# A change to a kernel

A Trainium2 kernel in raw Bass. Each change is traced through the code before it is run; then its result is given, and at the end why.

## The inputs

From the reference program:

~~~python
kernel_name = 'mk_recurrent_d1_jaxref_r8_e7a584'
_drawn_inputs = setup_inputs
def setup_inputs(seed: int=0):
    np.random.seed(seed)
    _w = jnp.asarray
    def _L0_attn_setup():
        import jax, jax.numpy as jnp
        import numpy as np
        DIM = 512
        N_HEADS = 32
        HEAD_DIM = DIM // N_HEADS
        key = jax.random.key(seed)
        k0, k1, k2, k3, k4 = jax.random.split(key, 5)
        B, T = (2, 256)
        x = jax.random.normal(k0, (B, T, DIM), dtype=jnp.float32)
        s = 1.0 / np.sqrt(DIM)
        wq = jax.random.normal(k1, (DIM, DIM), dtype=jnp.float32) * s
        wk = jax.random.normal(k2, (DIM, HEAD_DIM), dtype=jnp.float32) * s
        wv = jax.random.normal(k3, (DIM, HEAD_DIM), dtype=jnp.float32) * s
        wo = jax.random.normal(k4, (DIM, DIM), dtype=jnp.float32) * s
        return {'x': x, 'wq': wq, 'wk': wk, 'wv': wv, 'wo': wo}
    _L0_attn_in = _L0_attn_setup()
    def _L0_ffn_setup():
        import jax, jax.numpy as jnp
        import numpy as np
        THRESHOLD = 3.0
        def _ste_quant_rows(a):
            scale = jnp.max(jnp.abs(a), axis=-1, keepdims=True) / 127.0
            scale = jnp.maximum(scale, 1e-08)
            q = jnp.clip(jnp.round(a / scale), -127.0, 127.0) * scale
            return a + jax.lax.stop_gradient(q - a)
        def _linear8bit(x, W, b):
            col_max = jnp.max(jnp.abs(x), axis=tuple(range(x.ndim - 1)))
            outlier = col_max > THRESHOLD
            x_in = jnp.where(outlier, 0.0, x)
            x_out = jnp.where(outlier, x, 0.0)
            y = _ste_quant_rows(x_in) @ _ste_quant_rows(W).T
            y = y + x_out @ W.T + b
            return y
        key = jax.random.key(seed)
        k1, k2, k3, k4, k5 = jax.random.split(key, 5)
        dim1, dim2 = (512, 2048)
        x = jax.random.normal(k1, (4, 256, dim1), dtype=jnp.float32)
        W1 = jax.random.normal(k2, (dim2, dim1), dtype=jnp.float32) * 0.02
        b1 = jax.random.normal(k3, (dim2,), dtype=jnp.float32) * 0.01
        W2 = jax.random.normal(k4, (dim1, dim2), dtype=jnp.float32) * 0.02
        b2 = jax.random.normal(k5, (dim1,), dtype=jnp.float32) * 0.01
        return {'x': x, 'W1': W1, 'b1': b1, 'W2': W2, 'b2': b2}
    _L0_ffn_in = _L0_ffn_setup()
    _d = {'L0_attn_x': _L0_attn_in['x'], 'L0_attn_wq': _L0_attn_in['wq'], 'L0_attn_wk': _L0_attn_in['wk'], 'L0_attn_wv': _L0_attn_in['wv'], 'L0_attn_wo': _L0_attn_in['wo'], 'L0_ffn_W1': _L0_ffn_in['W1'], 'L0_ffn_b1': _L0_ffn_in['b1'], 'L0_ffn_W2': _L0_ffn_in['W2'], 'L0_ffn_b2': _L0_ffn_in['b2']}
    _x0 = _d['L0_attn_x']
    _d['L0_attn_x'] = jax.random.normal(jax.random.fold_in(jax.random.key(seed), 1), (4, 512, 512), dtype=_x0.dtype)
    del _x0
    return _d
def setup_inputs(seed=0):
    import zlib
    import numpy as np
    out = dict(_drawn_inputs(seed))
    spreads = {}
    factors = {'L0_ffn_b1': 64.0, 'L0_ffn_b2': 62.185}
    for name, (base, spread) in spreads.items():
        noise = np.random.default_rng([zlib.crc32(name.encode()), seed]).standard_normal(out[name].shape)
        drawn = base * np.exp(spread * noise) if base else spread * noise
        out[name] = jnp.asarray(drawn.astype(out[name].dtype))
    for name, factor in factors.items():
        out[name] = (out[name] * factor).astype(out[name].dtype)
    return out
~~~

## The kernel

This version passes the check below. Parts that the changes do not touch are left out, as marked.

~~~python
from contextlib import ExitStack
import concourse.bass as bass
from concourse import mybir
ALU = mybir.AluOpType
ACT = mybir.ActivationFunctionType
AX_X = mybir.AxisListType.X
F32 = mybir.dt.float32
F32R = mybir.dt.float32r
BF16 = mybir.dt.bfloat16
P = 128
BANK = 512
LN_EPS = 1e-5
THRESHOLD = 3.0
QMAX = 127.0
SCALE_MIN = 1e-8
MAGIC = 12582912.0
SPARE, RUN, STEP = 100, 5, 2.0 ** 25
def block_layernorm_attention_ffn(nc, x, wq, wk, wv, wo, W1, b1, W2, b2, out):
    B, T, D = x.shape
    HD = wk.shape[1]
    H = D // HD
    F = W1.shape[0]
    N = B * T
    KT = D // P
    NT = N // P
    QT = T // P
    FT = F // P
    HPF = P // HD
    U = B * KT
# ... lines 30 to 32 left out
    out_rows = out.rearrange("b t d -> (b t) d")
    xn_d = nc.dram_tensor("xn_scratch", (N, D), F32, kind="Internal").ap()
    xe_d = nc.dram_tensor("xe_scratch", (N, D), F32, kind="Internal").ap()
# ... lines 36 to 38 left out
    w2t_d = nc.dram_tensor("w2t_scratch", (FT, P, D), F32, kind="Internal").ap()
    with ExitStack() as whole:
        def sem(name):
            return whole.enter_context(nc.semaphore(name))
        def sb_in(ctx):
            return lambda name, shape, dt=F32: ctx.enter_context(nc.sbuf_tensor(name, shape, dt))
# ... lines 45 to 61 stand in the diff
        wol = sa("wol", [P, KT, D], F32R)
        km = sa("km", [P, B, 2, T], F32R)
        ks = sa("ks", [P, B, 2, T], F32R)
        vones = sa("vones", [P, B, QT, 2 * HD])
        stack = [sa("stack0", [P, NPAIR, T], F32R)]
        later_q = sa("later_q", [P, P])
        def fill_spare(i):
            spare = slice(6 * HD, P)
            return nc.gpsimd.tensor_copy(stack[i][spare, :, :].rearrange("r h (j k) -> r (h j) k", k=P),
                                         later_q[spare, :].rearrange("r (o k) -> r o k", o=1)
# ... lines 72 to 84 stand in the diff
        wo_in = xa[:, 0:KT, :]
        kvf, kvh, kvl = ob[:, 0, :], ob[:, 1, :], w1t_0[:, :]
        bnst = sp_("bnst", [P, NT, 6])
        mv = sp_("mv", [P, NT, 2])
        ve = sp_("ve", [P, NT])
        sd = sp_("sd", [P, NT])
        rstd = sp_("rstd", [P, NT])
        nt_ = sp_("newton", [P, NT])
# ... lines 93 to 152 left out
        with nc.Block() as block:
# ... lines 154 to 186 left out
            def _(pool):
# ... lines 188 to 192 left out
                nc.gpsimd.memset(wkvh[:, :, 6 * HD:7 * HD].bitcast(F32), 0.0).then_inc(s_wkvz, 1)
                nc.gpsimd.memset(wkvl[:, :, 6 * HD:7 * HD].bitcast(F32), 0.0).then_inc(s_wkvz, 1)
# ... lines 195 to 204 left out
                for n, lo, size, v in bands:
# ... lines 206 to 209 left out
                                                 fill=0.0, base=lo + size - 1, pattern=[[0, 1]],
                                                 channel_multiplier=-1))
# ... lines 212 to 218 stand in the diff
                    step(nc.gpsimd.memset(tile[:, :], 0.0))
# ... lines 220 to 229 left out
                for g in range(B):
# ... lines 231 to 233 left out
                    for p in range(2):
                        nc.gpsimd.tensor_tensor(ks[:, g, p, :], km[:, g, p, :].bitcast(F32),
                                                cols[:, 4 + p:5 + p].broadcast_to([P, T]), ALU.add).then_inc(s_ks, 1)
# ... lines 237 to 387 left out
            def _(pe):
# ... lines 389 to 402 left out
                for kind, g, k in a_order:
                    xh, xl = xth[g % 2], xtl[g % 2]
                    dst = bank((kind, g, k))
# ... lines 406 to 444 left out
                    if kind == "b1":
                        pe.wait_ge(s_wload["b1"], 16)
                        nc.tensor.transpose(dst[:, 0:FT], b1_in[:, :], ident[0:FT, 0:FT]).then_inc(s_pa, 1)
                    if kind == "magic":
                        pe.wait_ge(s_magc, 1)
                        for c in range(KT):
                            last = nc.tensor.matmul(dst[:, P * c:P * (c + 1)], ones_b[:, :], diag[:, c, :],
# ... lines 452 to 454 left out
        stack += [sa(f"stack{i}", [P, NPAIR, T], F32R) for i in (1, 2)]
        NP_ = NPAIR * sum(T - P * k for k in range(QT))
        probs = [sa(f"probs{p}", [P, NP_]) for p in range(2)]
# ... lines 458 to 470 stand in the diff
        w1_rec = sa("w1_rec", [P, 2])
        xs = sa("xs", [P, 3])
        MAXB, STB, PVB, MISCB = (0, 1, 2), (3, 4, 5), 6, 7
        NMAX, NST = len(MAXB), len(STB)
# ... lines 475 to 477 left out
        BANKS = [(0, 0, 1), (0, 1, 1), (0, 2, 1), (0, 3, 1), (1, 0, 1), (1, 1, 1), (1, 2, 1), (1, 3, 1),
                 (2, 0, 2), (2, 2, 2), (3, 0, 4)]
        NB = len(BANKS)
        KT_END = [4, 8, 10, 11]
        GROUPS = [(0, 1), (2, 3)]
        NG = len(GROUPS)
        s_sm = [sem(f"stack_maxima{i}") for i in range(3)]
# ... lines 485 to 488 left out
        s_exp = sem("exp_done")
        s_msk = sem("probs_masked")
        s_pv = sem("pv_done")
# ... lines 492 to 500 left out
        s_obs = [sem(f"projected_stored{i}") for i in range(2)]
        s_obt = sem("projected_tail_stored")
        s_xl = sem("xn_tile_loaded")
        s_xm = sem("x_inliers_ready")
# ... lines 505 to 507 left out
        s_xes = sem("x_quantized_stored")
# ... lines 509 to 511 left out
        s_tt = sem("tail_rows_transposed")
        s_w1n = [sem(f"w1_loaded{i}") for i in range(2)]
# ... lines 514 to 519 stand in the diff
        MAX_AT = 3
        STEPS = CH * (U + 3) + LAG
# ... lines 522 to 524 left out
        XLOAD_AT, XMASK_AT, XSCALE_AT, XROUND_AT, XBACK_AT, XSTORE_AT = -1, 15, 21, 25, 26, 30
# ... lines 526 to 535 left out
        def unit_at(g, at):
            t = g - CH - LAG - at
            return t // CH if t % CH == 0 and 0 <= t < CH * U else -1
        def maximized(g, after):
            t = g - after
            return t // CH - 1 if t > 0 and t % CH == 0 and t // CH <= U else -1
        def projected(g, after=0):
# ... lines 543 to 546 left out
                    return (b, *table[t])
            return (-1, -1, -1)
# ... lines 549 to 554 stand in the diff
        def tail_tile(g, after=0):
            i, r = divmod(g - after - CH * U - 1, TAIL_STEP)
            return i if r == 0 and 0 <= i < EARLY else -1
        misc = []
        for g in range(STEPS):
            if maximized(g, MAX_AT) >= 0:
                misc.append(("m", maximized(g, MAX_AT), 0))
# ... lines 562 to 567 left out
        def pv_count(u, p, group):
            return NG * (2 * u + p) + group + 1
# ... lines 570 to 573 left out
        with nc.Block() as block:
            def evict(act, b, j):
# ... lines 576 to 578 left out
                if i >= 2 and i not in TAIL_OUT:
                    act.wait_ge(s_obs[i % 2], 16 * min(i // 2, (NT - QT) // 2))
                nc.scalar.copy(projected_rows(i), ps[:, bank_of(("o", b, j)), :]).then_inc(s_ob, 1)
            def quantize_x(dve, i, part):
                if part == 0:
# ... lines 584 to 586 left out
                    nc.vector.tensor_reduce(xs[:, 0:1], xm[:, :], AX_X, ALU.max,
                                            apply_absolute_value=True).then_inc(s_xst, 1)
# ... lines 589 to 601 left out
            def _(sp):
                def queries(u):
                    if u >= 3:
                        sp.wait_ge(s_st, 2 * NB * (u - 2))
                    stack_queries(sp, u)
                def maxima(u):
# ... lines 608 to 610 left out
                    sp.dma_start(stack[u % 3][6 * HD:6 * HD + 4, :, :].bitcast(F32),
                                 mhl[:, :].bitcast(F32)).then_inc(s_sm[u % 3], 16)
                queries(1)
                queries(2)
                for g in range(STEPS):
# ... lines 616 to 620 left out
                    u = unit_at(g, XSTORE_AT)
                    if u >= 0:
                        sp.wait_ge(s_xe, u + 1)
                        sp.dma_start(xe_d[P * u:P * (u + 1), :], xm[:, :]).then_inc(s_xes, 16)
                    i = tail_tile(g, -5)
                    if i >= 0:
                        sp.wait_ge(s_xes, 16 * (i + 1))
# ... lines 628 to 636 stand in the diff
                    if maximized(g, MAX_AT + 2) >= 0:
                        maxima(maximized(g, MAX_AT + 2))
                    b, j, k = projected(g, 2)
                    if b >= 0 and k == KT - 1:
                        n = QT * b + j
                        sp.wait_ge(s_ob, n + 1)
# ... lines 643 to 649 stand in the diff
                    fill_spare(i).then_inc(s_z, 1)
                    pool.wait_ge(s_z, i + 1)
                for g in range(STEPS):
                    u = unit_at(g, XMASK_AT)
                    if u >= 0:
                        pool.wait_ge(s_xl, 16 * (u + 1))
                        if u:
                            pool.wait_ge(s_xes, 16 * u)
                        nc.gpsimd.tensor_tensor(xm[:, :], xi[:, :], inlier_row[:, :],
                                                ALU.mult).then_inc(s_xm, 1)
                    u = unit_at(g, XROUND_AT)
                    if u >= 0:
                        pool.wait_ge(s_xt, u + 1)
                        nc.gpsimd.tensor_tensor(xm[:, :], xm[:, :], magic_row[:, :],
                                                ALU.subtract).then_inc(s_xr, 1)
                    if unit_at(g, W1_ROUND_AT) == U - 1:
                        pool.wait_ge(s_w1m, 1)
                        nc.gpsimd.tensor_tensor(w1t_0[:, :], w1t_0[:, :], magic_row[:, :],
                                                ALU.subtract).then_inc(s_w1r, 1)
# ... lines 669 to 692 left out
            def _(act):
                for g in range(STEPS):
                    u, s_ = scored(g)
                    if 0 <= u < U and s_ < 2 * NB:
# ... lines 697 to 701 left out
                        if u:
                            act.wait_ge(s_pv, pv_count(u - 1, p, group_of(kt)))
                        o = P_OFF[kt] + h0 * w
                        nc.scalar.activation(probs[p][:, o:o + nh * w], ps[:, STB[n % NST], 0:nh * w],
                                             ACT.Exp).then_inc(s_exp, 1)
# ... lines 707 to 711 left out
                    u = unit_at(g, XBACK_AT)
# ... lines 713 to 715 left out
                    if maximized(g, MAX_AT + 1) >= 0:
                        u = maximized(g, MAX_AT + 1)
                        n = misc_at[("m", u, 0)]
                        act.wait_ge(s_mf, n + 1)
# ... lines 720 to 725 stand in the diff
                    i = tail_tile(g, 1)
                    if i >= 0:
                        act.wait_ge(s_tt, i + 1)
                        nc.scalar.copy(big_h[:, :, P * i:P * (i + 1)],
                                       ps[:, MAXB[i % NMAX], :].rearrange("p (k t) -> p k t", k=KT)).then_inc(s_xh, 1)
            @block.vector
            def _(dve):
# ... lines 733 to 738 left out
                def normalize(u, part):
                    if part == 0:
                        dve.wait_ge(s_pv, pv_count(u, 0, NG - 1))
# ... lines 742 to 745 left out
                    if part == 1:
                        dve.wait_ge(s_pv, pv_count(u, 1, NG - 1))
# ... lines 748 to 759 left out
                for g in range(STEPS):
                    if g < CH * U:
# ... lines 762 to 767 left out
                        if m == 3:
                            src = bank.rearrange("p (s a k) -> p s a k", s=2, a=2)
                            dst = mine[:, QT:QT + 2, :].rearrange("p s (a h) -> p s a h", a=2)[:, :, :, hp]
                        else:
# ... lines 772 to 774 left out
                            dst = mine[:, qt, :].rearrange("p (a h) -> p a h", a=2)[:, p0:p0 + npar, hp]
# ... lines 776 to 787 left out
                    if i >= 0:
                        dve.wait_ge(s_xh, i + 1)
                        nc.vector.tensor_tensor(big_l[:, :, P * i:P * (i + 1)],
                                                ps[:, MAXB[i % NMAX], :].rearrange("p (k t) -> p k t", k=KT),
                                                big_h[:, :, P * i:P * (i + 1)].bitcast(F32),
                                                ALU.subtract).then_inc(s_xlo, 1)
                    if unit_at(g, W1_SCALE_AT) == U - 1:
                        dve.wait_ge(s_w1n[0], 16)
                        nc.vector.tensor_reduce(w1_rec[:, 0:1], xi[:, :], AX_X, ALU.max,
                                                apply_absolute_value=True).then_inc(s_w1st, 1)
                        dve.wait_ge(s_w1st, 1)
                        nc.vector.tensor_scalar(w1_scale[:, 0:1], w1_rec[:, 0:1], 1.0 / QMAX, SCALE_MIN, ALU.mult,
                                                ALU.max).then_inc(s_w1st, 1)
                        dve.wait_ge(s_w1st, 2)
                        nc.vector.reciprocal(w1_rec[:, 1:2], w1_scale[:, 0:1]).then_inc(s_w1st, 1)
                        dve.wait_ge(s_w1st, 3)
# ... lines 804 to 809 stand in the diff
                        if u >= 2:
# ... lines 811 to 814 left out
                        nc.vector.tensor_tensor(row_hl[:, u % 2, :, 1, :], whole, high, ALU.subtract).then_inc(s_rl, 1)
            @block.tensor
            def _(pe):
                def max_piece(u, c):
# ... lines 819 to 827 left out
                    for qt, own, p0, npar in PIECES[m]:
# ... lines 829 to 831 left out
                        if m == 1:
                            dst = bank.rearrange("p (a k) -> p a k", a=2)[:, :, keys]
                        else:
                            dst = bank[:, o:o + npar * w].rearrange("p (a k) -> p a k", a=npar)
# ... lines 836 to 873 left out
                def project(b, j, k):
                    dst = ps[:, bank_of(("o", b, j)), :]
# ... lines 876 to 887 left out
                def maxima(u):
                    pe.wait_ge(s_rl, u + 1)
                    dst = misc_bank(("m", u, 0))
# ... lines 891 to 895 left out
                for g in range(STEPS):
# ... lines 897 to 909 left out
                    if i >= 0:
                        pe.wait_ge(s_tr[i % 2], 16 * (i // 2 + 1))
                        if i < NMAX:
                            pe.wait_ge(s_red, CH * U)
                        else:
                            pe.wait_ge(s_xlo, i - NMAX + 1)
                        for k in range(KT):
# ... lines 917 to 952 stand in the diff
        s_he = sem("h_evicted")
        s_hst = [sem(f"h_stored{i}") for i in range(2)]
        s_cm = sem("feature_max_step")
        s_c2 = sem("feature_magic_ready")
# ... lines 957 to 972 stand in the diff
        with nc.Block() as block:
# ... lines 974 to 978 left out
            def h_tile(f):
                return hs[f % 2][:, :] if f < SPILL else h_on[:, f - SPILL, :]
# ... lines 981 to 1002 stand in the diff
                    j, part = divmod(f, KT)
                    sp.wait_ge(s_w2ev, f + 1)
                    sp.dma_start(w2t_d[KT * part:KT * (part + 1), :, P * j:P * (j + 1)].rearrange("q p o -> p q o"),
                                 w2e[f % 2][:, :].rearrange("p (q o) -> p q o", q=KT)).then_inc(s_w2st_d[f % 2], 16)
                    if part == KT - 1 and j + 1 < KT:
                        sp.dma_start(w2n[:, :], W2[P * (j + 1):P * (j + 2), :]).then_inc(s_w2n, 16)
                    if f < SPILL:
                        sp.wait_ge(s_he, NC * (f + 1))
                        sp.dma_start(h_d[f, :, :], hs[f % 2][:, :]).then_inc(s_hst[f % 2], 16)
                for i in range(2):
                    sp.wait_ge(s_w2st_d[i], 16 * FT // 2)
                    sp.wait_ge(s_hst[i], 16 * ((SPILL + 1 - i) // 2))
            @block.gpsimd
            def _(pool):
                nc.gpsimd.memset(absmax[:, :], 0.0).then_inc(s_acc, 1)
                def round_w1(f):
                    pool.wait_ge(s_w1m, f + 1)
                    nc.gpsimd.tensor_tensor(w1t[f % 2][:, :], w1t[f % 2][:, :], magic_row[:, :],
                                            ALU.subtract).then_inc(s_w1r, 1)
# ... lines 1022 to 1025 left out
            def _(act):
                def high_w1(f):
                    n = aux_at[("w1", f)]
                    act.wait_ge(s_aux, n + 1)
                    if f >= 2:
                        act.wait_ge(s_hb, NC * (f - 1))
                    nc.scalar.copy(w1h[f % 2][:, :, :].rearrange("p k f -> p (k f)"),
                                   ps[:, 4 + n % 4, :]).then_inc(s_w1hi, 1)
                def high_x(i):
                    n = aux_at[("x", i)]
# ... lines 1036 to 1053 stand in the diff
                        nc.scalar.activation(h_tile(f)[:, BANK * c:BANK * (c + 1)], ps[:, c, :], ACT.Identity,
                                             bias=b1_col[:, f:f + 1], scale=w1_scale[:, f:f + 1]).then_inc(s_he, 1)
                        if c == (0 if f == FT - 1 else 1) and f:
                            abs_h(act, f - 1)
                        if c == 2 and f + 1 < FT:
                            high_w1(f + 1)
# ... lines 1060 to 1067 left out
            def _(dve):
                def scale_w1(f):
                    dve.wait_ge(s_w1n[f % 2], 16 * (f // 2 + 1))
                    nc.vector.tensor_reduce(cst[:, 0:1], w1n[f % 2][:, :], AX_X, ALU.max,
                                            apply_absolute_value=True).then_inc(s_w1st, 1)
                    dve.wait_ge(s_w1st, 3 * f + 1)
                    nc.vector.tensor_scalar(w1_scale[:, f:f + 1], cst[:, 0:1], 1.0 / QMAX, SCALE_MIN, ALU.mult,
                                            ALU.max).then_inc(s_w1st, 1)
# ... lines 1076 to 1082 stand in the diff
                def low_w1(f):
                    n = aux_at[("w1", f)]
                    dve.wait_ge(s_w1hi, f + 1)
                    nc.vector.tensor_tensor(w1l[f % 2][:, :, :].rearrange("p k f -> p (k f)"), ps[:, 4 + n % 4, :],
                                            w1h[f % 2][:, :, :].rearrange("p k f -> p (k f)").bitcast(F32),
                                            ALU.subtract).then_inc(s_w1lo, 1)
                def low_x(i):
                    n = aux_at[("x", i)]
                    dve.wait_ge(s_xh, i + 1)
                    nc.vector.tensor_tensor(big_l[:, :, P * i:P * (i + 1)],
                                            ps[:, 4 + n % 4, :].rearrange("p (k t) -> p k t", k=KT),
                                            big_h[:, :, P * i:P * (i + 1)].bitcast(F32),
# ... lines 1095 to 1107 stand in the diff
                    dve.wait_ge(s_he, NC * (f + 1))
                    nc.vector.tensor_reduce(inl2[:, f:f + 1], h_tile(f), AX_X, ALU.max,
                                            apply_absolute_value=True).then_inc(s_cm, 1)
                    dve.wait_ge(s_cm, f + 1)
                    nc.vector.tensor_scalar(magic2[:, f:f + 1], inl2[:, f:f + 1], THRESHOLD, MAGIC, ALU.is_le,
                                            ALU.mult).then_inc(s_c2, 1)
                    nc.vector.tensor_scalar(inl2[:, f:f + 1], inl2[:, f:f + 1], THRESHOLD, None,
                                            ALU.is_le).then_inc(s_c2, 1)
                def accumulate_max(f):
# ... lines 1117 to 1134 stand in the diff
                    if f:
                        accumulate_max(f - 1)
                f = FT - 1
                for c in range(NC):
                    dve.wait_ge(s_he, NC * f + c + 1)
                    nc.vector.tensor_reduce(cmax[:, c:c + 1], h_tile(f)[:, BANK * c:BANK * (c + 1)], AX_X,
                                            ALU.max, apply_absolute_value=True).then_inc(s_cm, 1)
                dve.wait_ge(s_cm, f + NC)
                nc.vector.tensor_reduce(inl2[:, f:f + 1], cmax[:, :], AX_X, ALU.max).then_inc(s_cm, 1)
                dve.wait_ge(s_cm, f + NC + 1)
                nc.vector.tensor_scalar(magic2[:, f:f + 1], inl2[:, f:f + 1], THRESHOLD, MAGIC, ALU.is_le,
                                        ALU.mult).then_inc(s_c2, 1)
# ... lines 1147 to 1155 left out
            def _(pe):
                def aux_bank(use):
                    n = aux_at[use]
                    if n >= 4:
                        kind, i = aux[n - 4]
                        pe.wait_ge({"x": s_xlo, "w1": s_w1lo, "w2": s_w2ev}[kind], i + 1)
                    return ps[:, 4 + n % 4, :]
                def transpose_x(i):
                    dst = aux_bank(("x", i))
                    pe.wait_ge(s_xel[(i - EARLY) % 2], 16 * ((i - EARLY) // 2 + 1))
                    for k in range(KT):
                        last = nc.tensor.transpose(dst[:, P * k:P * (k + 1)], xe[(i - EARLY) % 2][:, P * k:P * (k + 1)],
                                                   ident[:, :])
                    last.then_inc(s_aux, 1)
                def transpose_w1(f):
                    dst = aux_bank(("w1", f))
                    pe.wait_ge(s_w1r, f + 1)
                    for k in range(KT):
                        last = nc.tensor.transpose(dst[:, P * k:P * (k + 1)], w1t[f % 2][:, P * k:P * (k + 1)],
                                                   ident[:, :])
                    last.then_inc(s_aux, 1)
                def transpose_w2(f):
                    j, part = divmod(f, KT)
                    dst = aux_bank(("w2", f))
                    pe.wait_ge(s_w2s, j + 1)
                    for q in range(KT):
# ... lines 1182 to 1195 stand in the diff
                            pe.wait_ge(s_xlo, QT * (c + 1))
                        if f:
                            pe.wait_ge(s_he, NC * (f - 1) + c + 1)
                        t = slice(BANK * c, BANK * (c + 1))
                        dst = ps[:, c, :]
                        for k in range(KT):
                            nc.tensor.matmul(dst, w1h[f % 2][:, k, :], big_h[:, k, t], start=(k == 0), stop=False)
                            nc.tensor.matmul(dst, w1h[f % 2][:, k, :], big_l[:, k, t], start=False, stop=False)
# ... lines 1204 to 1206 left out
                for kind, i in aux[-4:]:
                    pe.wait_ge({"x": s_xlo, "w1": s_w1lo, "w2": s_w2ev}[kind], i + 1)
# ... lines 1209 to 1217 left out
        HALF = N // 2
# ... lines 1219 to 1236 left out
        HT = HALF // P
        ab4 = absmax[:, :].rearrange("p (i d) -> p i d", i=4)
        yb = [ab4[:, i, :] for i in range(4)] + [yb2[:, i, :] for i in range(4)]
# ... lines 1240 to 1263 left out
        s_sol = [sem(f"attended_loaded{i}") for i in range(LB)]
        s_late = [sem(f"late_rows_loaded{i}") for i in range(HT)]
        s_gz = sem("gated")
        s_z = sem("residual_added")
        s_out = [sem(f"out_stored{i}") for i in range(HT)]
        BIAS_BY_DVE = (HT + 1, HT + 3, HT + 5, HT + 6, HT + 7)
        TOGETHER, AHEAD = 3, 1
        def partners(i):
            if i < HT:
                return sob[i % LB][:, :], xb[i % LB][:, :]
            return h_on[:, i - HT, 0:D], h_on[:, i - HT, D:2 * D]
        def round_multiplied(engine, m):
            hf, kk = divmod(m, FT)
            if kk == FT - 1:
                engine.wait_ge(s_sum, HT * (hf + 1))
            else:
                engine.wait_ge(s_mm, (FT - 1) * hf + kk + 1)
        with nc.Block() as block:
            @block.sync
            def _(sp):
# ... lines 1284 to 1294 left out
                def load_last(i):
                    if LB <= i < HT:
                        sp.wait_ge(s_z, i - LB + 1)
                    if i == HT:
                        sp.wait_ge(s_q1, FT + ON)
                    loaded = s_sol[i % LB] if i < HT else s_late[i - HT]
                    so_to, x_to = partners(i)
                    sp.dma_start(so_to, so_d[P * i:P * (i + 1), :]).then_inc(loaded, 16)
                    sp.dma_start(x_to, x_rows[P * i:P * (i + 1), :]).then_inc(loaded, 16)
                def store(i):
                    sp.wait_ge(s_z, i + 1)
                    sp.dma_start(out_rows[P * i:P * (i + 1), :], yb[i % HT]).then_inc(s_out[i % HT], 16)
                load_w2(0)
                load_w2(1)
                load_h(0)
                load_h(1)
                sp.dma_start(b2_row[:, :], b2.rearrange("(o n) -> o n", o=1).broadcast_to([P, D])).then_inc(s_b2, 16)
                for i in range(2):
                    sp.wait_ge(s_obs[i], 16 * (NT // 2 - 1))
                for i in range(LB):
                    load_last(i)
                for m in range(M2):
# ... lines 1317 to 1321 left out
                    if 0 <= i < HT:
                        store(i)
                        if i + LB < HT:
                            load_last(i + LB)
                    if FT + ON <= m:
                        for i in range(HT + (m - FT - ON) * HT // SPILL, HT + (m - FT - ON + 1) * HT // SPILL):
                            load_last(i)
                for i in range(HT, NT):
                    store(i)
                for i in range(HT):
                    sp.wait_ge(s_out[i], 16 * NT // HT)
            @block.gpsimd
            def _(pool):
                pool.wait_ge(s_b2, 16)
                def bias(i):
                    pool.wait_ge(s_y1, i + 1)
                    nc.gpsimd.tensor_tensor(yb[i % HT], yb[i % HT], b2_row[:, :], ALU.add).then_inc(s_y2, 1)
                def residual(i):
                    pool.wait_ge(s_gz, i + 1)
                    nc.gpsimd.tensor_tensor(yb[i % HT], yb[i % HT], partners(i)[1],
# ... lines 1342 to 1350 left out
            def _(act):
                def silu(i):
# ... lines 1353 to 1357 left out
                    nc.scalar.activation(yb[i % HT], yb[i % HT], ACT.Silu).then_inc(s_g, 1)
# ... lines 1359 to 1380 left out
            def _(dve):
# ... lines 1382 to 1398 left out
                def quantize_h(m):
# ... lines 1400 to 1410 left out
                    nc.vector.tensor_tensor(hq[m % 2][:, :], src, rec_row[:, t], ALU.mult).then_inc(s_q1, 1)
                    dve.wait_ge(s_q1, m + 1)
                    nc.vector.tensor_scalar(hq[m % 2][:, :], hq[m % 2][:, :], magic2[:, f:f + 1],
                                            magic2[:, f:f + 1], ALU.add, ALU.subtract).then_inc(s_q2, 1)
                def low_w2(m):
                    dve.wait_ge(s_v3, m + 1)
                    nc.vector.tensor_tensor(w2l[m % RB], w2f[m % 2], w2h[m % RB].bitcast(F32),
                                            ALU.subtract).then_inc(s_v4, 1)
                def low_h(m):
                    dve.wait_ge(s_q3, m + 1)
                    nc.vector.tensor_tensor(hql[m % RB], hq[m % 2][:, :], hqh[m % RB].bitcast(F32),
                                            ALU.subtract).then_inc(s_q4, 1)
                def take(i):
                    if i == 0:
                        dve.wait_ge(s_rr, NC + 1)
                    dve.wait_ge(s_sum, i + 1)
                    if i >= HT:
                        dve.wait_ge(s_out[i % HT], 16)
                    nc.vector.scalar_tensor_tensor(out=yb[i % HT], in0=ps[:, i % HT, :],
                                                   scalar=h_scale[:, i:i + 1], in1=w2_row[:, :],
                                                   op0=ALU.mult, op1=ALU.mult).then_inc(s_y1, 1)
                def add_bias(i):
                    dve.wait_ge(s_y1, i + 1)
                    nc.vector.tensor_tensor(yb[i % HT], yb[i % HT], b2_row[:, :], ALU.add).then_inc(s_y3, 1)
                def gate(i):
                    dve.wait_ge(s_g, i + 1)
                    if i < HT:
                        dve.wait_ge(s_sol[i % LB], 32 * (i // LB + 1))
                    else:
                        dve.wait_ge(s_late[i - HT], 32)
                    nc.vector.tensor_tensor(yb[i % HT], yb[i % HT], partners(i)[0],
                                            ALU.mult).then_inc(s_gz, 1)
# ... lines 1443 to 1445 left out
                dve.wait_ge(s_rr, NC // 2)
# ... lines 1447 to 1449 left out
                dve.wait_ge(s_rr, NC)
# ... lines 1451 to 1519 left out
def kernel(**inputs):
# ... lines 1521 to 1526 left out
    for name in _INS:
        a = _np.ascontiguousarray(inputs[name])
        arrays[f"in_{name}_dram"] = a
        args.append(nc.dram_tensor(f"in_{name}_dram", a.shape, _mybir.dt.from_np(a.dtype), kind="ExternalInput").ap())
    for i, (shape, dtype) in enumerate(_OUTS):
        dt = _mybir.dt.from_np(_np.dtype(dtype))
        args.append(nc.dram_tensor(f"out_{i}_dram", shape, dt, kind="ExternalOutput").ap())
# ... lines 1534 to 1537 left out
~~~

## The check

Each version is built for the chip and then run in the instruction-level simulator with its race detector on. The run must end, and the outputs must be finite and agree with the reference within bounds. A version can fail by a data race, a semaphore race, a deadlock, NaN or inf, wrong values, a read of memory that it has not written, or a refusal by the build. The simulator fills memory that was never written with NaN and refuses most reads of bytes that still belong to an earlier tile. The race detector takes semaphore waits and drains, with what follows from them, as order. Queue order serves between TensorE's matmuls and transposes, except in the row-tile case below; on another engine it does not order a compute instruction's write after an earlier compute instruction's read, whatever the distance. It also counts as data races, when nothing orders them, two engines on one PSUM bank and 32-partition quadrant, reads included; two matmuls from different row tiles of one tiling mode into one bank and quadrant; and two Pool instructions in which different Q7 cores both read or both write the same 16 partitions, the cores being counted from each operand's start partition. A wait on an engine's compute instruction covers its earlier compute instructions. Most reads of SBUF or PSUM bytes last written under another tensor's name are refused, padding included.

## Change 1, to the kernel above

~~~diff
--- before.py
+++ after.py
@@ -45,17 +45,19 @@
         sb = sb_in(whole)
         ps = whole.enter_context(nc.psum_tensor("ps", [P, 8, BANK], F32))
         ident = sb("ident", [P, P])
-        ident_b = sb("ident_b", [P, P], BF16)
-        ones_b = sb("ones_b", [P, P], BF16)
-        ones_f = sb("ones_f", [P, P])
         magic_row = sb("magic_row", [P, D])
         inlier_row = sb("inlier_row", [P, D])
         b1_col = sb("b1_col", [P, FT])
         big_h = sb("big_h", [P, KT, N], F32R)
         big_l = sb("big_l", [P, KT, N], F32R)
         w1_scale = sb("w1_scale", [P, FT])
+        w2_scale = sb("w2_scale", [P, KT])
+        cst = sb("cst", [P, 4])
         ob = sb("projected_rows", [P, 2, D])
         w1t_0 = sb("w1t_first", [P, D])
+        w1h_0 = sb("w1_high_first", [P, KT, P], F32R)
+        w1l_0 = sb("w1_low_first", [P, KT, P], F32R)
+        flat = [w[:, :, :].rearrange("p k f -> p (k f)") for w in (w1h_0, w1l_0)]
         attn_ctx = ExitStack()
         sa = sb_in(attn_ctx)
         woh = sa("woh", [P, KT, D], F32R)
@@ -72,13 +74,14 @@
                                          .broadcast_to([P - 6 * HD, NPAIR * QT, P]))
         prep = ExitStack()
         sp_ = sb_in(prep)
+        ident_b = sp_("ident_b", [P, P], BF16)
+        ones_b = sp_("ones_b", [P, P], BF16)
         xa = sp_("xa", [P, 2 * QT, D])
         wk_in = sp_("wk_in", [P, KT, HD])
         wv_in = sp_("wv_in", [P, KT, HD])
         wqh = sp_("wqh", [P, KT, D], F32R)
         wql = sp_("wql", [P, KT, D], F32R)
-        wkvh = sp_("wkvh", [P, KT, P], F32R)
-        wkvl = sp_("wkvl", [P, KT, P], F32R)
+        wkvh, wkvl = w1h_0, w1l_0
         xth = [sp_(f"xth{i}", [P, KT, BANK], F32R) for i in range(2)]
         xtl = [sp_(f"xtl{i}", [P, KT, BANK], F32R) for i in range(2)]
         wq_in = [ob[:, 0, :], ob[:, 1, :], w1t_0[:, :], magic_row[:, :]]
@@ -212,7 +215,6 @@
                     step(nc.gpsimd.tensor_tensor(cols[:, n:n + 1], cols[:, n:n + 1], band[:, :], ALU.add))
                 nc.gpsimd.memset(vones[:, :, :, :], 1.0).then_inc(s_const, 1)
                 nc.gpsimd.memset(ones_b[:, :], 1.0)
-                nc.gpsimd.memset(ones_f[:, :], 1.0)
                 pool.wait_ge(s_const, 1)
                 nc.gpsimd.tensor_copy(ident_b[:, :], ident[:, :]).then_inc(s_const, 1)
                 def steps_along(tile, values):
@@ -458,13 +460,13 @@
         P_OFF = [NPAIR * sum(T - P * j for j in range(k)) for k in range(QT)]
         rowmax = sa("rowmax", [P, 2, QT + 2, HPF])
         row_hl = sa("row_hl", [P, 2, QT, 2, HPF])
-        mhl = sa("mhl", [2 * HPF, T], F32R)
         ta = sa("ta", [P, T // 32, 32])
         tb = sa("tb", [P, T // 32, 32])
         rec = sa("rec", [P, 2, T // 32])
         def attended(part, u):
             b, f = divmod(u, KT)
             return part[:, f, T * b:T * (b + 1)]
+        mhl = flat[1][0:2 * HPF, :]
         xi = sa("xi", [P, D])
         xm = sa("xm", [P, D])
         tail_rows = sa("tail_rows", [P, 2, D])
@@ -514,6 +516,12 @@
         s_w1st = sem("w1_scale_step")
         s_w1m = sem("w1_scaled")
         s_w1r = sem("w1_rounded")
+        s_w2p = sem("first_w2_loaded")
+        s_w2st = sem("w2_scale_step")
+        s_xel = [sem(f"xe_loaded{i}") for i in range(QT)]
+        s_w1t = sem("first_w1_transposed")
+        s_w1hi = sem("w1_high")
+        s_w1lo = sem("w1_low")
         s_xh = sem("xe_high")
         s_xlo = sem("xe_low")
         LAG = 11
@@ -549,6 +557,8 @@
         EARLY = NT - QT
         TAIL_STEP = 2
         W1_LOAD_AT, W1_SCALE_AT, W1_ROUND_AT = 21, 30, 31
+        W2_LOAD_AT, W2_SCALE_AT = 28, 38
+        W1_TURN_AT, W1_HIGH_AT, W1_LOW_AT = 36, 37, 37
         TAIL_OUT = (NT - QT, NT - QT + 1)
         def projected_rows(i):
             return tail_rows[:, i % 2, :] if i in TAIL_OUT else ob[:, i % 2, :]
@@ -628,9 +638,16 @@
                         if i >= 2:
                             sp.wait_ge(s_tt, i - 1)
                         sp.dma_start(tail_rows[:, i % 2, :], xe_d[P * i:P * (i + 1), :]).then_inc(s_tr[i % 2], 16)
+                    if unit_at(g, XSTORE_AT + 1) == U - 1:
+                        sp.wait_ge(s_xm, NT)
+                        sp.wait_ge(s_xes, 16 * (EARLY + 1))
+                        sp.dma_start(inlier_row[:, :], xe_d[P * EARLY:P * (EARLY + 1), :]).then_inc(s_xel[0], 16)
                     if unit_at(g, W1_LOAD_AT) == U - 1:
                         sp.wait_ge(s_xt, NT)
                         sp.dma_start(xi[:, :], W1[0:P, :]).then_inc(s_w1n[0], 16)
+                    if unit_at(g, W2_LOAD_AT) == U - 1:
+                        sp.wait_ge(s_pv, pv_count(U - 1, 0, NG - 1))
+                        sp.dma_start(probs[0][:, 0:F], W2[0:P, :]).then_inc(s_w2p, 16)
                     u = unit_at(g, 2 * NB + 1)
                     if 0 <= u < U - 3:
                         queries(u + 3)
@@ -643,7 +660,6 @@
                         sp.dma_start(so_d[P * n:P * (n + 1), :], projected_rows(n)
                                      ).then_inc(s_obt if n in TAIL_OUT else s_obs[n % 2], 16)
                 sp.wait_ge(s_xes, 16 * NT)
-                sp.wait_ge(s_obt, 16 * len(TAIL_OUT))
             @block.gpsimd
             def _(pool):
                 for i in (1, 2):
@@ -720,6 +736,9 @@
                         if u:
                             act.wait_ge(s_sm[(u - 1) % 3], 16 * ((u - 1) // 3 + 1))
                         nc.scalar.copy(mhl[:, :], ps[0:2 * HPF, MISCB, :]).then_inc(s_mh, 1)
+                    if unit_at(g, W1_HIGH_AT) == U - 1:
+                        act.wait_ge(s_w1t, 1)
+                        nc.scalar.copy(flat[0], ps[:, STB[0], :]).then_inc(s_w1hi, 1)
                     b, j, k = projected(g, 1)
                     if b >= 0 and k == KT - 1:
                         evict(act, b, j)
@@ -804,6 +823,20 @@
                         nc.vector.scalar_tensor_tensor(out=w1t_0[:, :], in0=xi[:, :], scalar=w1_rec[:, 1:2],
                                                        in1=magic_row[:, :], op0=ALU.mult,
                                                        op1=ALU.add).then_inc(s_w1m, 1)
+                    if unit_at(g, W2_SCALE_AT) == U - 1:
+                        dve.wait_ge(s_w2p, 16)
+                        nc.vector.tensor_reduce(cst[:, 2:3], probs[0][:, 0:F], AX_X, ALU.max,
+                                                apply_absolute_value=True).then_inc(s_w2st, 1)
+                        dve.wait_ge(s_w2st, 1)
+                        nc.vector.tensor_scalar(w2_scale[:, 0:1], cst[:, 2:3], 1.0 / QMAX, SCALE_MIN, ALU.mult,
+                                                ALU.max).then_inc(s_w2st, 1)
+                        dve.wait_ge(s_w2st, 2)
+                        nc.vector.reciprocal(cst[:, 3:4], w2_scale[:, 0:1]).then_inc(s_w2st, 1)
+                    if unit_at(g, W1_LOW_AT) == U - 1:
+                        dve.wait_ge(s_w1hi, 1)
+                        dve.wait_ge(s_sm[(U - 1) % 3], 16 * ((U - 1) // 3 + 1))
+                        nc.vector.tensor_tensor(flat[1], ps[:, STB[0], :], flat[0].bitcast(F32),
+                                                ALU.subtract).then_inc(s_w1lo, 1)
                     if maximized(g, 0) >= 0:
                         u = maximized(g, 0)
                         whole, high = rowmax[:, u % 2, 0:QT, :], row_hl[:, u % 2, :, 0, :]
@@ -917,36 +950,37 @@
                             last = nc.tensor.transpose(ps[:, MAXB[i % NMAX], P * k:P * (k + 1)],
                                                        tail_rows[:, i % 2, P * k:P * (k + 1)], ident[:, :])
                         last.then_inc(s_tt, 1)
+                    if unit_at(g, W1_TURN_AT) == U - 1:
+                        pe.wait_ge(s_w1r, 1)
+                        pe.wait_ge(s_exp, 2 * NB * U)
+                        for k in range(KT):
+                            last = nc.tensor.transpose(ps[:, STB[0], P * k:P * (k + 1)], w1t_0[:, P * k:P * (k + 1)],
+                                                       ident[:, :])
+                        last.then_inc(s_w1t, 1)
         attn_ctx.close()
         ffn = ExitStack()
         sf = sb_in(ffn)
         ON = FT - SPILL
         h_on = sf("h_on", [P, ON, N])
         absmax = sf("absmax", [P, N])
-        w2_scale = sf("w2_scale", [P, KT])
         magic2 = sf("magic2", [P, FT])
         one = ExitStack()
         s1 = sb_in(one)
         NC = N // BANK
-        xe = [ob[:, i, :] for i in range(2)]
         w1n = [s1(f"w1n{i}", [P, D]) for i in range(2)]
         w1t = [w1t_0, s1("w1t_second", [P, D])]
-        w1h = [s1(f"w1h{i}", [P, KT, P], F32R) for i in range(2)]
-        w1l = [s1(f"w1l{i}", [P, KT, P], F32R) for i in range(2)]
+        w1h = [w1h_0, s1("w1_high_second", [P, KT, P], F32R)]
+        w1l = [w1l_0, s1("w1_low_second", [P, KT, P], F32R)]
         w2n = s1("w2n", [P, F])
         w2e = [s1(f"w2e{i}", [P, D]) for i in range(2)]
         hs = [s1(f"hs{i}", [P, N]) for i in range(2)]
+        xe = [inlier_row[:, :]] + [hs[1][:, D * i:D * (i + 1)] for i in range(3)]
         habs = s1("habs", [P, N])
-        cst = s1("cst", [P, 4])
         inl2 = s1("inl2", [P, FT])
         cmax = s1("cmax", [P, NC])
-        s_xel = [sem(f"xe_loaded{i}") for i in range(2)]
         s_w2n = sem("w2_loaded")
-        s_w2st = sem("w2_scale_step")
         s_w2s = sem("w2_scaled")
         s_aux = sem("aux_full")
-        s_w1hi = sem("w1_high")
-        s_w1lo = sem("w1_low")
         s_w2ev = sem("w2_evicted")
         s_w2st_d = [sem(f"w2_stored{i}") for i in range(2)]
         s_hb = sem("h_full")
@@ -957,16 +991,16 @@
         s_ab = sem("h_abs_ready")
         s_acc = sem("absmax_step")
         s_t2 = sem("absmax_transposed")
-        def w2_chunk(f):
-            return 1 if f else NC - 1
+        def w2_group(f, c):
+            return {(1, 1): 0, (1, NC - 1): 1}.get((f, c), f if f > 1 and c == 1 else -1)
         def late_x(f, c):
             return range(EARLY + 2 * c - 2, EARLY + 2 * c) if f == 0 and c in (1, 2) else ()
-        aux = [("w1", 0)]
+        aux = []
         for f in range(FT):
             for c in range(NC):
                 aux += [("x", i) for i in late_x(f, c)]
-                if c == w2_chunk(f):
-                    aux.append(("w2", f))
+                if w2_group(f, c) >= 0:
+                    aux.append(("w2", w2_group(f, c)))
                 if c == 2 and f + 1 < FT:
                     aux.append(("w1", f + 1))
         aux_at = {use: n for n, use in enumerate(aux)}
@@ -981,22 +1015,17 @@
             @block.sync
             def _(sp):
                 def load_x(i):
-                    if i < EARLY + 2:
-                        sp.wait_ge(s_obs[(i - EARLY) % 2], 16 * (NT // 2 - 1))
-                    else:
-                        sp.wait_ge(s_aux, aux_at[("x", i - 2)] + 1)
-                    sp.dma_start(xe[(i - EARLY) % 2], xe_d[P * i:P * (i + 1), :]).then_inc(s_xel[(i - EARLY) % 2], 16)
+                    sp.dma_start(xe[i - EARLY], xe_d[P * i:P * (i + 1), :]).then_inc(s_xel[i - EARLY], 16)
                 def load_w1(f):
                     if f >= 2:
                         sp.wait_ge(s_w1m, f - 1)
                     sp.dma_start(w1n[f % 2][:, :], W1[P * f:P * (f + 1), :]).then_inc(s_w1n[f % 2], 16)
-                load_x(EARLY)
                 load_x(EARLY + 1)
                 load_w1(1)
+                for i in range(EARLY + 2, NT):
+                    load_x(i)
                 load_w1(2)
                 sp.dma_start(w2n[:, :], W2[0:P, :]).then_inc(s_w2n, 16)
-                for i in range(EARLY + 2, NT):
-                    load_x(i)
                 for f in range(FT):
                     if f + 3 < FT:
                         load_w1(f + 3)
@@ -1036,18 +1065,20 @@
                     act.wait_ge(s_aux, n + 1)
                     nc.scalar.copy(big_h[:, :, P * i:P * (i + 1)],
                                    ps[:, 4 + n % 4, :].rearrange("p (k t) -> p k t", k=KT)).then_inc(s_xh, 1)
-                high_w1(0)
                 for f in range(FT):
                     for c in range(NC):
                         for i in late_x(f, c):
                             high_x(i)
-                        if c == w2_chunk(f):
-                            n = aux_at[("w2", f)]
+                        q = w2_group(f, c)
+                        if q >= 0:
+                            n = aux_at[("w2", q)]
                             act.wait_ge(s_aux, n + 1)
-                            if f >= 2:
-                                act.wait_ge(s_w2st_d[f % 2], 16 * (f // 2))
-                            nc.scalar.copy(w2e[f % 2][:, :], ps[:, 4 + n % 4, :]).then_inc(s_w2ev, 1)
+                            if q >= 2:
+                                act.wait_ge(s_w2st_d[q % 2], 16 * (q // 2))
+                            nc.scalar.copy(w2e[q % 2][:, :], ps[:, 4 + n % 4, :]).then_inc(s_w2ev, 1)
                         act.wait_ge(s_hb, NC * f + c + 1)
+                        if c == 0 and f == 1:
+                            act.wait_ge(s_obt, 16 * len(TAIL_OUT))
                         if c == 0 and 2 <= f < SPILL:
                             act.wait_ge(s_hst[f % 2], 16 * (f // 2))
                             act.wait_ge(s_cm, f - 1)
@@ -1076,7 +1107,9 @@
                     dve.wait_ge(s_w1st, 3 * f + 2)
                     nc.vector.reciprocal(cst[:, 1:2], w1_scale[:, f:f + 1]).then_inc(s_w1st, 1)
                     dve.wait_ge(s_w1st, 3 * f + 3)
-                    if f >= 2:
+                    if f == 2:
+                        dve.wait_ge(s_w1t, 1)
+                    if f > 2:
                         dve.wait_ge(s_aux, aux_at[("w1", f - 2)] + 1)
                     nc.vector.scalar_tensor_tensor(out=w1t[f % 2][:, :], in0=w1n[f % 2][:, :], scalar=cst[:, 1:2],
                                                    in1=magic_row[:, :], op0=ALU.mult, op1=ALU.add).then_inc(s_w1m, 1)
@@ -1095,13 +1128,14 @@
                                             ALU.subtract).then_inc(s_xlo, 1)
                 def scale_w2(j):
                     dve.wait_ge(s_w2n, 16 * (j + 1))
-                    nc.vector.tensor_reduce(cst[:, 2:3], w2n[:, :], AX_X, ALU.max,
-                                            apply_absolute_value=True).then_inc(s_w2st, 1)
-                    dve.wait_ge(s_w2st, 3 * j + 1)
-                    nc.vector.tensor_scalar(w2_scale[:, j:j + 1], cst[:, 2:3], 1.0 / QMAX, SCALE_MIN, ALU.mult,
-                                            ALU.max).then_inc(s_w2st, 1)
-                    dve.wait_ge(s_w2st, 3 * j + 2)
-                    nc.vector.reciprocal(cst[:, 3:4], w2_scale[:, j:j + 1]).then_inc(s_w2st, 1)
+                    if j:
+                        nc.vector.tensor_reduce(cst[:, 2:3], w2n[:, :], AX_X, ALU.max,
+                                                apply_absolute_value=True).then_inc(s_w2st, 1)
+                        dve.wait_ge(s_w2st, 3 * j + 1)
+                        nc.vector.tensor_scalar(w2_scale[:, j:j + 1], cst[:, 2:3], 1.0 / QMAX, SCALE_MIN, ALU.mult,
+                                                ALU.max).then_inc(s_w2st, 1)
+                        dve.wait_ge(s_w2st, 3 * j + 2)
+                        nc.vector.reciprocal(cst[:, 3:4], w2_scale[:, j:j + 1]).then_inc(s_w2st, 1)
                     dve.wait_ge(s_w2st, 3 * j + 3)
                     nc.vector.tensor_scalar(w2n[:, :], w2n[:, :], cst[:, 3:4], None, ALU.mult).then_inc(s_w2s, 1)
                 def feature_max(f):
@@ -1117,18 +1151,18 @@
                     dve.wait_ge(s_ab, f + 1)
                     dve.wait_ge(s_acc, f + 1)
                     nc.vector.tensor_tensor(absmax[:, :], absmax[:, :], habs[:, :], ALU.max).then_inc(s_acc, 1)
-                low_w1(0)
                 scale_w1(1)
-                scale_w2(0)
                 for f in range(FT):
                     if f == 0:
                         for i in range(EARLY, NT):
                             low_x(i)
+                        low_w1(1)
+                        scale_w2(0)
                     if f:
                         feature_max(f - 1)
                     if f + 2 < FT:
                         scale_w1(f + 2)
-                    if f + 1 < FT:
+                    if 0 < f < FT - 1:
                         low_w1(f + 1)
                     if f % KT == KT - 1 and f + 1 < FT:
                         scale_w2((f + 1) // KT)
@@ -1182,14 +1216,13 @@
                         c = P * (KT * part + q)
                         last = nc.tensor.transpose(dst[:, P * q:P * (q + 1)], w2n[:, c:c + P], ident[:, :])
                     last.then_inc(s_aux, 1)
-                transpose_w1(0)
                 for f in range(FT):
                     pe.wait_ge(s_w1lo, f + 1)
                     for c in range(NC):
                         for i in late_x(f, c):
                             transpose_x(i)
-                        if c == w2_chunk(f):
-                            transpose_w2(f)
+                        if w2_group(f, c) >= 0:
+                            transpose_w2(w2_group(f, c))
                         if c == 2 and f + 1 < FT:
                             transpose_w1(f + 1)
                         if f == 0:
~~~

### Trace

1. Hunks in order.
 - Allocations: `ident_b`, `ones_b` move to `prep`; `ones_f` goes; `w2_scale`, `cst`, `w1h_0`, `w1l_0`, `flat` become whole-kernel tensors.
 - `wkvh, wkvl = w1h_0, w1l_0`; `ones_f` memset removed.
 - `mhl` becomes `flat[1][0:2 * HPF, :]`.
 - Semaphores `s_w2p`, `s_w2st`, `s_xel` (QT of them), `s_w1t`, `s_w1hi`, `s_w1lo` are created earlier; step constants for W2 and the W1 turn.
 - SP loads one xe tile into `inlier_row` and the first W2 rows into `probs[0]`; the end wait on `s_obt` is dropped.
 - ACT copies bank `STB[0]` into `flat[0]`; DVE scales W2 and writes `flat[1]`; PE transposes `w1t_0` into `STB[0]`.
 - FFN: `xe` has four entries, `inlier_row` and thirds of `hs[1]`; `w1h`/`w1l` first entries are carried over.
 - `w2_group` replaces `w2_chunk`; `aux` starts empty.
 - SP `load_x` uses `xe[i - EARLY]` and `s_xel[i - EARLY]`.
 - ACT drops `high_w1(0)`, waits `s_obt` at f=1, c=0; `scale_w1` has a special f=2; DVE reorders; PE drops `transpose_w1(0)`.

2. Sizes: D=512, HD=16, T=512, B=4, so KT=4, NT=16, QT=4, HPF=8, U=16, EARLY=12, NG=2, NB=11, NC=4. `mhl` is [16, 512], as before.

3. Does the DVE write of `flat[1]` overwrite `mhl` while its last DMA still reads it? The DVE waits `s_sm[(U - 1) % 3]`, which is `s_sm[0]`, for 16 * (15 // 3 + 1) = 96. `maxima` increments `s_sm[0]` for u = 0, 3, 6, 9, 12, 15, six times 16. That is exactly 96, so the last DMA has landed.

4. Early W1 work: `unit_at(g, 36) == 15` gives g = 16 * CH + 47. Pool rounds at g = 16 * CH + 42 and increments `s_w1r`. PE waits `s_w1r` 1 and `s_exp` 2 * 11 * 16 = 352, the total number of exps, so ACT's reads of bank 3 are over. ACT then waits `s_w1t`, DVE waits `s_w1hi`. ACT's read of the bank precedes DVE's read by that semaphore, so there is no bank collision between them. The chain is acyclic.

5. W2 scale: the DMA into `probs[0][:, 0:F]` waits `pv_count(15, 0, 1)`, = 2 * 30 + 1 + 1 = 62, which is the last PV group reading that half. F = 2048 floats fit inside the 5120 of `probs` if NPAIR is 4; that line is left out. DVE waits `s_w2p` 16, then steps `s_w2st` 1, 2, 3. The later `scale_w2(0)` skips those and waits 3 * 0 + 3, which has been met. `scale_w1` touches only `cst` columns 0 and 1, so the reciprocal in column 3 survives.

6. `inlier_row` load: SP waits `s_xm` 16, all the printed readers (Pool's masks), and `s_xes` 16 * 13, so rows 12 of `xe_d` are stored. Pool waits `s_xes` 16 * u before it rewrites `xm`, so stores never overlap and the count is unambiguous. Increment: `s_xel[0]` by 16, once. No printed line of the later phases reads `inlier_row` as a mask.

7. Now the consumer of the FFN loads. The new SP lines are `sp.dma_start(xe[i - EARLY], ...).then_inc(s_xel[i - EARLY], 16)`, called for i = 13, 14, 15. Totals at the end: `s_xel[0]` = 16 (step 6), `s_xel[1]` = 16, `s_xel[2]` = 16, `s_xel[3]` = 16. There is no second `load_x(EARLY)`: its call is removed.

8. PE's `transpose_x` reads `pe.wait_ge(s_xel[(i - EARLY) % 2], 16 * ((i - EARLY) // 2 + 1))` and transposes `xe[(i - EARLY) % 2]`. Does a hunk alter it? The hunk before PE's covers old lines 1117 onward to the DVE loop, and the next starts at old line 1182, inside `transpose_w2`. Counting from the printed `def _(pe)` after line 1155, `transpose_x` occupies lines 1163 to 1169, between these hunks. It is untouched and still indexes modulo 2.

9. By hand at f=0. `late_x(0, 1)` = range(12, 14).
 - i=12: `s_xel[0]` >= 16, met; reads `xe[0]`, right.
 - i=13: `s_xel[1]` >= 16, met; reads `xe[1]`, right.
 `late_x(0, 2)` = range(14, 16).
 - i=14: `s_xel[0]` >= 16 * (2 // 2 + 1) = 32. The semaphore ends at 16.
 - i=15 would want `s_xel[1]` >= 32 likewise.
 Can anything else raise `s_xel[0]`? Printed increments are only the `inlier_row` load and `load_x`, and `load_x(12)` is never called. The old second definition of `s_xel` is removed, so the name refers to the four-entry list. PE stops at c=2 of f=0 for good.

10. What else hangs with it: `aux_bank` for n=2 (x14) needs no slot wait, so PE stops on the `s_xel` wait itself. ACT waits `s_aux` 3 in `high_x(14)`, DVE waits `s_xh` 15 in `low_x(14)`, and SP waits `s_w2ev` 1. Nobody can free PE.

11. Could a race come first? Dropping the `s_obt` wait leaves the tail stores reading `tail_rows` while FFN tensors reuse those bytes. ACT's new wait at f=1, c=0 covers h writes from f=1 on, but `load_x` into `hs[1]`, the `absmax` memset and other first writes do not wait on it. Whether one of them lies over `tail_rows` depends on SPILL, which is in a left-out line, so an overlap is possible but not shown. DVE's `feature_max(0)` needs `s_he` 4, which PE's stop at c=2 prevents.

12. Remaining places: `flat[0]` is written by ACT from `s_w1t`, and its FFN readers on PE wait `s_w1lo` 1, which DVE posts after `s_w1hi`. `scale_w1(2)` overwrites `w1t_0` only after `s_w1t`. These orders hold. `aux` slots stay consistent between the engines, since all use `aux_at`.

13. Weighing: the wait for 32 on a semaphore that reaches 16 is certain on every schedule. The overlay race of step 11 depends on an unseen address. Forecast: PE hangs at transposing x tile 14, and the run cannot end.

Verdict before the run: it deadlocks (chance of passing: 3 in 100).

### Result

The version deadlocked.

~~~text
DeadlockException: Deadlock detected!
simulate(): machine quiescent with 41 timeline(s) still parked — deadlock:
  core 0 I-7173: parked on SemWait { wait: SyncWait { sync_type: semaphore, id: 199, ant_name: Some("w2_evicted"), wait_mode: sem_ge_imm, wait_value: Some(1), wait_reg: None }, receive_overhead_ns: 0 }
  core 0 I-7255: parked on SemWait { wait: SyncWait { sync_type: semaphore, id: 183, ant_name: Some("w1_scaled"), wait_mode: sem_ge_imm, wait_value: Some(3), wait_reg: None }, receive_overhead_ns: 35 }
  core 0 I-7293: parked on SemWait { wait: SyncWait { sync_type: semaphore, id: 198, ant_name: Some("aux_full"), wait_mode: sem_ge_imm, wait_value: Some(3), wait_reg: None }, receive_overhead_ns: 8 }
[cut]
~~~

## Trying a fix

Step 9 found it: PE stops at x tile 14, whose s_xel[0] wait wants 32 against 16. The message shows its followers from step 10: aux_full at 3, w2_evicted at 1, and w1_scaled at 3 behind DVE. The repair must index transpose_x's semaphore and buffer as load_x does.

~~~diff
--- before.py
+++ after.py
@@ -1197,7 +1197,7 @@
                 def transpose_x(i):
                     dst = aux_bank(("x", i))
-                    pe.wait_ge(s_xel[(i - EARLY) % 2], 16 * ((i - EARLY) // 2 + 1))
+                    pe.wait_ge(s_xel[i - EARLY], 16)
                     for k in range(KT):
-                        last = nc.tensor.transpose(dst[:, P * k:P * (k + 1)], xe[(i - EARLY) % 2][:, P * k:P * (k + 1)],
+                        last = nc.tensor.transpose(dst[:, P * k:P * (k + 1)], xe[i - EARLY][:, P * k:P * (k + 1)],
                                                    ident[:, :])
                     last.then_inc(s_aux, 1)
~~~

Tiles 12 to 15 now each wait for 16 on their own semaphore and read their own buffer, so PE leaves f=0. The aux order agrees on PE, ACT and DVE, and ACT rewrites hs[1] only after the transposes. The remaining risk is what the hang hid: the tail stores may still read tail_rows under an FFN tensor such as inl2, which DVE writes without waiting on s_obt. That address rests on left-out lines. Chance of passing: 77 in 100.

The patched version passed the check.

The run confirms that the two lines of `transpose_x` cure the deadlock on the check's inputs; the patched version was not run on a chip. It gives up no part of the change. One detail of the try needs correcting: step 10 names `s_aux` at 3 and `s_w2ev` at 1, but not "w1_scaled" at 3. That wait fits Pool's `round_w1(2)`, which waits for DVE's `scale_w1(2)`, and DVE is held in `low_x(14)`. The forecast's worry about `tail_rows` was marked as resting on left-out lines, and no race was reported.

## Why change 1 failed

The deciding rule is arithmetic in the code: a wait can pass only if the increments of its own semaphore reach its value. Before the change `load_x` also used `% 2`, so loads 12 and 14 raised one semaphore to 32. The old buffer index would also have reread tile 12's buffer for tile 14. The Trainium skill's DMA page counts a finished load as the full 16, so a chip would hang too (not run).

The trace in hindsight. Step 9 decided it, with step 8 establishing that `transpose_x` was untouched.

Step 1 is false in "thirds of `hs[1]`": `hs[1]` has N = 2048 columns and each slice has D = 512, so these are three of its four quarters. It is also loose in saying that all the listed semaphores are created earlier: `s_w2p` and `s_w1t` are new. Nothing rested on either.

Step 5's `probs` width rested on a left-out NPAIR, and step 11's doubt over `tail_rows` on the unseen SPILL. The patch does not touch those lines, and the patched version keeps them without a reported race; that settles the doubt for the check, not for the chip.

To carry over. When a change gives each load its own buffer and semaphore in place of a rotating pair, recompute every consumer's index and wait value against the new total per semaphore, including consumers outside the diff.
